# A change to a kernel

A Trainium2 kernel in raw Bass. Each change is traced through the code before it is run; then its result is given, and at the end why.

## The inputs

From the reference program:

~~~python
kernel_name = 'mk_dlrm_tower_d1_rec_r8_e66ad3'
~~~

The reference program's inputs, by name, type and shape:

~~~text
r_dense_features: float32 [2048, 128]
ids: int32 [2048, 26]
tbl_0: float32 [12500, 128]
tbl_1: float32 [1250, 128]
tbl_2: float32 [1250, 128]
tbl_3: float32 [1250, 128]
tbl_4: float32 [1000, 128]
tbl_5: float32 [1000, 128]
tbl_6: float32 [1250, 128]
tbl_7: float32 [12500, 128]
tbl_8: float32 [12500, 128]
tbl_9: float32 [125000, 128]
tbl_10: float32 [12500, 128]
tbl_11: float32 [1000, 128]
tbl_12: float32 [1250, 128]
tbl_13: float32 [1000, 128]
tbl_14: float32 [12500, 128]
tbl_15: float32 [12500, 128]
tbl_16: float32 [1000, 128]
tbl_17: float32 [1250, 128]
tbl_18: float32 [1000, 128]
tbl_19: float32 [12500, 128]
tbl_20: float32 [1000, 128]
tbl_21: float32 [1250, 128]
tbl_22: float32 [1000, 128]
tbl_23: float32 [1000, 128]
tbl_24: float32 [12500, 128]
tbl_25: float32 [1250, 128]
W_top1: float32 [607, 512]
b_top1: float32 [512]
W_top2: float32 [512, 256]
b_top2: float32 [256]
W_top3: float32 [256, 1]
~~~

## The kernel

This version passes the check below.

~~~python
from contextlib import ExitStack
import concourse.bass as bass
from concourse import mybir
F32 = mybir.dt.float32
I32 = mybir.dt.int32
U32 = mybir.dt.uint32
F32R = mybir.dt.float32r
ALU = mybir.AluOpType
ACT = mybir.ActivationFunctionType
B, D, F = 2048, 128, 26
C = F + 1
T = 128
PAIR = 2 * T
NP = B // PAIR
N1, N2 = 512, 256
QUAD = 4
GS = T // 4
BLK = 4 * C
BLKC = 4 * F
GB = 4
NG = GS // GB
HALF = C // 2
RPC = 9
KP = RPC * HALF
NCH = C * HALF // KP
M1, M2 = N1 // 128, N2 // 128
SEL = 7
VS = 1000
VC = -(-VS // 128)
VR = VS - 128 * (VC - 1)
STAGES = BLKC * GS // (VC * D)
RING = 3
EARLY = 2
NGATHER = F - SEL
QUADS = [range(k, min(k + QUAD, NGATHER)) for k in range(0, NGATHER, QUAD)]
NQ = len(QUADS)
HIGH = -(1 << 12)
def feature_order(sizes):
    last = [n for n in range(F) if sizes[n] == VS][-SEL:]
    return [n for n in range(F) if n not in last] + last
def pair_rows():
    rows = [C * p + k for p in range(C - 1) for k in range(HALF)]
    return rows + list(range(HALF, 2 * HALF))
PIECES = ((slice(0, 128), slice(0, VC - 1)), (slice(0, VR), slice(VC - 1, VC)))
def selections(q, first, second):
    n, early = NQ, 0 if first else EARLY if second else 1
    if not (first or second):
        q, n = q - 1, n - 1
        if q < 0:
            return range(0)
    return range(early + q * (SEL - early) // n, early + (q + 1) * (SEL - early) // n)
def program(nc, x_t, ids, ids_t, tables, w_dense, w_pairs, b1, w2, b2, w3, out):
    ctx = ExitStack()
    with ctx:
        def sb(name, shape, dt=F32):
            return ctx.enter_context(nc.sbuf_tensor(name, shape, dt))
        def ps(name):
            return ctx.enter_context(nc.psum_tensor(name, [128, 512], F32))
        def sem(name):
            return ctx.enter_context(nc.semaphore(name))
        square = nc.dram_tensor("square", (C * F, PAIR), F32, kind="Internal").ap()
        ident = sb("ident", [128, 128])
        index = [sb(f"index{a}", [T, F], I32) for a in range(2)]
        rows = [sb(f"rows{a}", [T, NGATHER, D]) for a in range(2)]
        feats = [sb(f"feats{a}", [D, GS, 4, C]) for a in range(2)]
        prods = [sb(f"prods{a}", [128, BLKC, GS]) for a in range(2)]
        piece = [prods[n].rearrange("p c g -> p (c g)")[:, k * VC * D:(k + 1) * VC * D]
                 .rearrange("p (c d) -> p c d", c=VC) for n in range(2) for k in range(STAGES)]
        masked = piece[-1]
        pairs = sb("pairs", [KP, NCH, PAIR])
        ids_all = sb("ids_all", [128, SEL, PAIR], I32)
        row_of = sb("row_of", [128, VC], I32)
        onehot = [sb(f"onehot{k}", [128, VC, PAIR], F32R) for k in range(RING)]
        high = [sb(f"high{k}", [128, VC, D], F32R) for k in range(SEL)]
        low = [sb(f"low{k}", [128, VC, D], F32R) for k in range(SEL)]
        dense = sb("dense", [D, B])
        h1 = sb("h1", [128, M1, PAIR])
        h2 = sb("h2", [128, M2, PAIR])
        wdense = sb("wdense", [D, 2, N1])
        wpairs = sb("wpairs", [KP, NCH, N1])
        w2s = sb("w2s", [128, M1, N2])
        w3s = sb("w3s", [128, M2])
        b1s = sb("b1s", [128, M1])
        b2s = sb("b2s", [128, M2])
        y = sb("y", [T, B // T])
        p_turn = [ps(f"p_turn{k}") for k in range(2)]
        p_gram = [ps(f"p_gram{k}") for k in range(2)]
        p_sel = [ps(f"p_sel{k}") for k in range(2)]
        p_mlp = ps("p_mlp")
        p_rows = ps("p_rows")
        def bank1(m, tail):
            return (p_turn + p_sel)[m] if tail else p_mlp
        def bank2(m, tail):
            return p_gram[m] if tail else p_mlp
        s_zero = sem("s_zero")
        s_ident = sem("s_ident")
        s_row_of = sem("s_row_of")
        s_rows_kept = sem("s_rows_kept")
        s_dense = sem("s_dense")
        s_weights = sem("s_weights")
        s_wdense = sem("s_wdense")
        s_table = [sem(f"s_table{k}") for k in range(SEL)]
        s_masked = sem("s_masked")
        s_high = sem("s_high")
        s_low = sem("s_low")
        s_index = [sem(f"s_index{a}") for a in range(2)]
        s_rows = [[sem(f"s_rows{a}_{q}") for q in range(NQ)] for a in range(2)]
        s_turned = sem("s_turned")
        s_feats = sem("s_feats")
        s_fdense = sem("s_fdense")
        s_ids_all = sem("s_ids_all")
        s_onehot = sem("s_onehot")
        s_sel = sem("s_sel")
        s_fsel = sem("s_fsel")
        s_gram = sem("s_gram")
        s_prods = sem("s_prods")
        s_stored = [sem(f"s_stored{a}") for a in range(2)]
        s_pairs = sem("s_pairs")
        s_last = [sem(f"s_last{c}") for c in range(NCH)]
        s_h1 = sem("s_h1")
        s_h1r = sem("s_h1r")
        s_h2 = sem("s_h2")
        s_h2r = sem("s_h2r")
        s_y = sem("s_y")
        s_yr = sem("s_yr")
        s_out = sem("s_out")
        s_passed = sem("s_passed")
        block = ctx.enter_context(nc.Block())
        @block.sync
        def _(sp):
            def load_index(i, a):
                sp.dma_start(index[a][:, :], ids[bass.ds((2 * i + a) * T, T), :]).then_inc(s_index[a], 16)
            def load_ids_all(i):
                src = ids_t[:, bass.ds(i * PAIR, PAIR)]
                src = src.rearrange("(o k) s -> o k s", o=1).to_broadcast([128, SEL, PAIR])
                sp.dma_start(ids_all[:, :, :], src).then_inc(s_ids_all, 16)
            def load_weights():
                sp.dma_start(wdense[:, :, :], w_dense.rearrange("a d n -> d a n")).then_inc(s_weights, 16)
                sp.dma_start(wpairs[:, :, :], w_pairs.rearrange("c p n -> p c n")).then_inc(s_weights, 16)
                sp.dma_start(w2s[:, :, :], w2.rearrange("(k p) n -> p k n", p=128)).then_inc(s_weights, 16)
                sp.dma_start(w3s[:, :], w3).then_inc(s_weights, 16)
                sp.dma_start(b1s[:, :], b1).then_inc(s_weights, 16)
                sp.dma_start(b2s[:, :], b2).then_inc(s_weights, 16)
            for a in range(2):
                load_index(0, a)
            for k in range(SEL):
                t = tables[F - 1 - k]
                whole = 128 * (VC - 1)
                raw = piece[k % STAGES]
                if k >= STAGES:
                    sp.wait_ge(s_low, 2 * (k - STAGES + 1))
                sp.dma_start(raw[:, 0:VC - 1, :], t[0:whole, :].rearrange("(c p) d -> p c d", p=128))\
                  .then_inc(s_table[k], 16)
                sp.dma_start(raw[0:VR, VC - 1, :], t[whole:VS, :]).then_inc(s_table[k], 16)
                if k == 0:
                    load_ids_all(0)
                if k == 1:
                    sp.dma_start(dense[:, 0:PAIR], x_t[:, 0:PAIR]).then_inc(s_dense, 16)
            def store(i, a, first=False):
                sp.wait_ge(s_prods, (2 * i + a + 1) * NG)
                sp.sem_inc(s_passed, 1)
                if a == 0 and not first:
                    sp.wait_ge(s_pairs, 64 * i)
                for j in range(4):
                    dst = square.rearrange("(f g) s -> f g s", g=F)
                    lo = a * T + j * GS
                    sp.dma_start(dst[:, :, lo:lo + GS], prods[a][C * j:C * j + C, F * j:F * j + F, :])\
                      .then_inc(s_stored[a], 16)
            def read_back(i, tiles, first=False):
                for a in tiles:
                    sp.wait_ge(s_stored[a], 64 * i + 64)
                    sp.sem_inc(s_passed, 1)
                if not first:
                    sp.wait_ge(s_h1, M1 * i)
                at, n = tiles[0] * T, len(tiles) * T
                for c in range(NCH):
                    done = s_last[c] if tiles == (1,) else s_pairs
                    k = min(RPC, C - 1 - c * RPC)
                    src = bass.AP(square.tensor, C * RPC * c * PAIR + at,
                                  [[C * PAIR, k], [PAIR, HALF], [1, n]])
                    sp.dma_start(pairs[0:k * HALF, c, at:at + n], src).then_inc(done, 16)
                src = bass.AP(square.tensor, HALF * PAIR + at, [[PAIR, HALF], [1, n]])
                sp.dma_start(pairs[KP - HALF:KP, NCH - 1, at:at + n], src).then_inc(done, 16)
            def pair(i, first=False, second=False, last=False):
                if not first:
                    store(i - 1, 1, first=second)
                    read_back(i - 1, (0, 1), first=second)
                if not last:
                    sp.wait_ge(s_onehot, SEL * (i + 1))
                    sp.sem_inc(s_passed, 1)
                    load_ids_all(i + 1)
                    sp.wait_ge(s_turned, NQ * (2 * i + 1))
                    sp.sem_inc(s_passed, 1)
                    load_index(i + 1, 0)
                if first:
                    sp.dma_start(dense[:, PAIR:B], x_t[:, PAIR:B]).then_inc(s_dense, 16)
                store(i, 0, first=first)
                if not last:
                    sp.wait_ge(s_turned, NQ * (2 * i + 2))
                    sp.sem_inc(s_passed, 1)
                    load_index(i + 1, 1)
                if first:
                    load_weights()
                if last:
                    read_back(i, (0,))
            pair(0, first=True)
            pair(1, second=True)
            with sp.Fori(2, NP - 1) as i:
                pair(i)
            pair(NP - 1, last=True)
            store(NP - 1, 1)
            read_back(NP - 1, (1,))
            sp.wait_ge(s_yr, NP + 1)
            sp.dma_start(out, y[:, :]).then_inc(s_out, 16)
            sp.wait_ge(s_out, 16)
        @block.gpsimd
        def _(pool):
            def pair(i, first=False):
                for a in range(2):
                    pool.wait_ge(s_index[a], 16 * (i + 1))
                    pool.sem_inc(s_passed, 1)
                    for q, quad in enumerate(QUADS):
                        if not first:
                            pool.wait_ge(s_turned, NQ * (2 * i - 2 + a) + q + 1)
                            pool.sem_inc(s_passed, 1)
                        for f in quad:
                            pool.indirect_dma_start(
                                out=rows[a][:, f, :], out_offset=None, in_=tables[f],
                                in_offset=bass.IndirectOffsetOnAxis(
                                    ap=index[a][:, f:f + 1].bitcast(U32), axis=0),
                            ).then_inc(s_rows[a][q], 16)
            pool.iota(row_of[:, :], pattern=[[128, VC]], base=0, channel_multiplier=1).then_inc(s_row_of, 1)
            pool.wait_ge(s_zero, 1)
            pool.affine_select(out=ident[:, :], in_=ident[:, :], compare_op=ALU.not_equal, fill=1.0,
                               base=0, pattern=[[-1, 128]], channel_multiplier=1).then_inc(s_ident, 1)
            pair(0, first=True)
            pair(1)
            with pool.Fori(2, NP) as i:
                pair(i)
        @block.tensor
        def _(pe):
            def turn(i, a, q, first=False):
                n = NQ * (2 * i + a) + q
                quad = QUADS[q]
                pe.wait_ge(s_rows[a][q], 16 * len(quad) * (i + 1))
                if not (first and a == 0 and q < 2):
                    pe.wait_ge(s_feats, n - 1)
                for k, f in enumerate(quad):
                    mm = pe.transpose(p_turn[(NQ * a + q) % 2][:, k * T:k * T + T], rows[a][:, f, :],
                                      ident[:, :])
                mm.then_inc(s_turned, 1)
            def select(i, k, first=False, second=False):
                n = SEL * i + k
                pe.wait_ge(s_onehot, n + 1)
                if first or second:
                    pe.wait_ge(s_high, 2 * (k + 1))
                    pe.wait_ge(s_low, 2 * (k + 1))
                if not (first and k < 2):
                    pe.wait_ge(s_fsel, n - 1 if SEL % 2 == 0 or k > 0 else n)
                for c in range(VC):
                    r = 128 if c < VC - 1 else VR
                    hot = onehot[k % RING][0:r, c, :]
                    for part in (high, low):
                        mm = pe.matmul(p_sel[k % 2][:, 0:PAIR], part[k][0:r, c, :], hot,
                                       start=(c == 0 and part is high),
                                       stop=(c == VC - 1 and part is low))
                mm.then_inc(s_sel, 1)
            def gram(i, a, banks):
                t = 2 * i + a
                if banks[0] == 0:
                    pe.wait_ge(s_feats, NQ * (t + 1))
                    pe.wait_ge(s_fsel, SEL * (i + 1))
                    pe.wait_ge(s_fdense, t + 1)
                for b in banks:
                    n = NG * t + b
                    if not (isinstance(n, int) and n < 2):
                        pe.wait_ge(s_prods, n - 1)
                    for k in range(GB):
                        group = feats[a][:, GB * b + k, :, :].rearrange("d j f -> d (j f)")
                        mm = pe.matmul(p_gram[b % 2][0:BLK, BLKC * k:BLKC * k + BLKC], group,
                                       feats[a][:, GB * b + k, :, 1:C], start=True, stop=True)
                    mm.then_inc(s_gram, 1)
            def layer1(i, m, first=False):
                if m >= 1:
                    pe.wait_ge(s_h1r, M1 * i + m)
                elif not first:
                    pe.wait_ge(s_yr, i)
                cols = slice(128 * m, 128 * m + 128)
                pe.matmul(bank1(m, False)[:, 0:PAIR], wdense[:, 0, cols], dense[:, bass.ds(i * PAIR, PAIR)],
                          start=True, stop=False)
                if m == 0:
                    pe.wait_ge(s_pairs, 64 * (i + 1))
                for c in range(NCH):
                    mm = pe.matmul(bank1(m, False)[:, 0:PAIR], wpairs[:, c, cols], pairs[:, c, :],
                                   start=False, stop=(c == NCH - 1))
                mm.then_inc(s_h1, 1)
            def layer1_dense(tile):
                for m in range(M1):
                    pe.matmul(bank1(m, True)[:, 0:T], wdense[:, 0, 128 * m:128 * m + 128],
                              dense[:, tile * T:tile * T + T], start=True, stop=False)
            def layer1_pairs(own, last=False):
                for c in range(NCH):
                    if last:
                        pe.wait_ge(s_last[c], 32 if c == NCH - 1 else 16)
                    elif c == 0:
                        pe.wait_ge(s_pairs, 64 * NP)
                    for m in range(M1):
                        mm = pe.matmul(bank1(m, True)[:, 0:T], wpairs[:, c, 128 * m:128 * m + 128],
                                       pairs[:, c, own], start=False, stop=(c == NCH - 1))
                        if c == NCH - 1:
                            mm.then_inc(s_h1, 1)
            def layer2(u, own, blocks=range(M2), tail=False):
                if not tail:
                    pe.wait_ge(s_h1r, M1 * (u + 1))
                for m in blocks:
                    if not tail and m >= 1:
                        pe.wait_ge(s_h2r, M2 * u + m)
                    for k in range(M1):
                        if tail and m == 0:
                            pe.wait_ge(s_h1r, M1 * u + k + 1)
                        mm = pe.matmul(bank2(m, tail)[:, 0:own.stop - own.start],
                                       w2s[:, k, 128 * m:128 * m + 128], h1[:, k, own],
                                       start=(k == 0), stop=(k == M1 - 1))
                    mm.then_inc(s_h2, 1)
            def layer3(u, own):
                for a in range(own.start // T, own.stop // T):
                    for k in range(M2):
                        if a == own.start // T and (k == 0 or own.stop - own.start == T):
                            pe.wait_ge(s_h2r, M2 * u + (k + 1 if own.stop - own.start == T else M2))
                        mm = pe.matmul(p_mlp[:, a:a + 1], h2[:, k, a * T:a * T + T], w3s[:, k:k + 1],
                                       start=(k == 0), stop=(k == M2 - 1))
                mm.then_inc(s_y, 1)
            both = slice(0, PAIR)
            def pair(i, first=False, second=False, last=False):
                if second:
                    gram(0, 1, range(NG))
                for q in range(NQ):
                    turn(i, 0, q, first)
                    if q < 2 and not (first or second):
                        gram(i - 1, 1, range(4 * q, 4 * q + 2))
                        if q == 0:
                            select(i, 0)
                        gram(i - 1, 1, range(4 * q + 2, 4 * q + 4))
                    for k in selections(q, first, second):
                        select(i, k, first, second)
                if second:
                    pe.wait_ge(s_weights, 96)
                    pe.wait_ge(s_wdense, 1)
                    pe.wait_ge(s_dense, 32)
                for q in range(NQ):
                    turn(i, 1, q, first)
                    if q < 2:
                        for b in range(4 * q, 4 * q + 4, 2):
                            if not first:
                                layer1(i - 1, b // 2, first=second)
                            gram(i, 0, (b, b + 1))
                    if first and q < EARLY:
                        select(1, q, second=True)
                    if q in (2, 3) and not (first or last):
                        layer2(i - 1, both, (q - 2,))
                    if q == NQ - 1 and not (first or last):
                        layer3(i - 1, both)
                    if q >= NQ - M2 and last:
                        layer2(i - 1, both, (q - NQ + M2,))
            pe.wait_ge(s_ident, 1)
            pair(0, first=True)
            pair(1, second=True)
            with pe.Fori(2, NP - 1) as i:
                pair(i)
            pair(NP - 1, last=True)
            gram(NP - 1, 1, range(NG))
            layer1_dense(2 * (NP - 1))
            layer3(NP - 2, both)
            layer1_pairs(slice(0, T))
            pe.wait_ge(s_prods, 2 * NP * NG)
            layer2(NP - 1, slice(0, T), tail=True)
            layer1_dense(2 * NP - 1)
            pe.wait_ge(s_yr, NP - 1)
            layer3(NP - 1, slice(0, T))
            layer1_pairs(slice(T, PAIR), last=True)
            layer2(NP, slice(T, PAIR), tail=True)
            pe.wait_ge(s_yr, NP)
            layer3(NP, slice(T, PAIR))
        @block.scalar
        def _(act):
            def keep(i, a, q, first=False):
                quad = QUADS[q]
                act.wait_ge(s_turned, NQ * (2 * i + a) + q + 1)
                dst = feats[a][:, :, :, 1 + quad[0]:1 + quad[-1] + 1].rearrange("d g j f -> d f j g")
                src = p_turn[(NQ * a + q) % 2][:, 0:len(quad) * T].rearrange("d (f j g) -> d f j g", j=4, g=GS)
                nc.scalar.activation(dst, src, ACT.Copy).then_inc(s_feats, 1)
            def high_bits(k):
                for m, (p, c) in enumerate(PIECES):
                    act.wait_ge(s_masked, 2 * k + m + 1)
                    nc.scalar.activation(high[k][p, c, :], masked[p, c, :], ACT.Copy).then_inc(s_high, 1)
            def keep_dense(i, a):
                src = dense[:, bass.ds((2 * i + a) * T, T)].rearrange("d (j g) -> d j g", j=4)
                nc.scalar.activation(feats[a][:, :, :, 0].rearrange("d g j -> d j g"), src,
                                     ACT.Copy).then_inc(s_fdense, 1)
            def keep_selected(i, k, first=False):
                f = C - 1 - k
                if k == 0 and not first:
                    act.wait_ge(s_gram, NG * 2 * i)
                act.wait_ge(s_sel, SEL * i + k + 1)
                for a in range(2):
                    src = p_sel[k % 2][:, a * T:a * T + T].rearrange("d (j g) -> d j g", j=4)
                    ins = nc.scalar.activation(feats[a][:, :, :, f].rearrange("d g j -> d j g"), src, ACT.Copy)
                ins.then_inc(s_fsel, 1)
            def keep_prods(i, a, banks, first=False):
                t = 2 * i + a
                if first and a == 1:
                    act.wait_ge(s_low, 2 * SEL)
                if banks[0] == 0 and not first:
                    act.wait_ge(s_stored[a], 64 * i)
                for b in banks:
                    act.wait_ge(s_gram, NG * t + b + 1)
                    src = p_gram[b % 2][0:BLK, 0:GB * BLKC].rearrange("p (g c) -> p c g", g=GB)
                    nc.scalar.activation(prods[a][0:BLK, :, GB * b:GB * b + GB], src, ACT.Copy)\
                      .then_inc(s_prods, 1)
            def pair(i, first=False, second=False):
                if not first:
                    act.wait_ge(s_gram, NG * (2 * i - 1))
                keep_dense(i, 0)
                if second:
                    keep_prods(0, 1, range(NG), first=True)
                for q in range(NQ):
                    keep(i, 0, q, first)
                    if not (first or second) and q < 2:
                        keep_prods(i - 1, 1, range(4 * q, 4 * q + 4))
                    if second and q == 0:
                        for k in range(EARLY):
                            keep_selected(i, k)
                    if q == 1 and not (first or second):
                        keep_selected(i, 0)
                    for k in selections(q, first, second):
                        if first and k + 2 < SEL:
                            high_bits(k + 2)
                        keep_selected(i, k, first)
                keep_dense(i, 1)
                for q in range(NQ):
                    keep(i, 1, q, first)
                    if q < 2:
                        keep_prods(i, 0, range(4 * q, 4 * q + 4), first=first)
            for k in range(2):
                high_bits(k)
            act.wait_ge(s_dense, 16)
            pair(0, first=True)
            act.wait_ge(s_dense, 32)
            pair(1, second=True)
            with act.Fori(2, NP) as i:
                pair(i)
            keep_prods(NP - 1, 1, range(NG))
        @block.vector
        def _(dve):
            def split(k):
                dve.wait_ge(s_table[k], 32)
                if k > 0:
                    dve.wait_ge(s_high, 2 * k)
                    dve.wait_ge(s_low, 2 * k)
                raw = piece[k % STAGES]
                for p, c in PIECES:
                    nc.vector.tensor_scalar(masked[p, c, :].bitcast(I32), raw[p, c, :].bitcast(I32),
                                            HIGH, None, ALU.bitwise_and).then_inc(s_masked, 1)
                dve.wait_ge(s_masked, 2 * (k + 1))
                for p, c in PIECES:
                    nc.vector.tensor_tensor(low[k][p, c, :], raw[p, c, :], masked[p, c, :],
                                            ALU.subtract).then_inc(s_low, 1)
            def make_onehot(i, k, first=False):
                if k == 0:
                    dve.wait_ge(s_ids_all, 16 * (i + 1))
                if k >= RING:
                    dve.wait_ge(s_sel, SEL * i + k - RING + 1)
                elif k == 0 and not first:
                    dve.wait_ge(s_sel, SEL * i)
                at = ids_all[:, k, :]
                at = bass.AP(at.tensor, at.offset, [list(at.ap[0]), [0, VC], [1, PAIR]])
                of = p_rows[:, 0:VC].bitcast(I32)
                of = bass.AP(of.tensor, of.offset, [list(of.ap[0]), [1, VC], [0, PAIR]])
                nc.vector.tensor_tensor(onehot[k % RING][:, :, :], at, of, ALU.is_equal).then_inc(s_onehot, 1)
            def relu1(u, own, m, tail=False):
                dve.wait_ge(s_h1, M1 * u + m + 1)
                nc.vector.tensor_scalar(h1[:, m, own], bank1(m, tail)[:, 0:own.stop - own.start],
                                        b1s[:, m:m + 1], 0.0, ALU.add, ALU.max).then_inc(s_h1r, 1)
            def relu2(u, own, m, tail=False):
                dve.wait_ge(s_h2, M2 * u + m + 1)
                nc.vector.tensor_scalar(h2[:, m, own], bank2(m, tail)[:, 0:own.stop - own.start],
                                        b2s[:, m:m + 1], 0.0, ALU.add, ALU.max).then_inc(s_h2r, 1)
            def result(u, tile, own):
                own = slice(own.start // T, own.stop // T)
                dve.wait_ge(s_y, u + 1)
                nc.vector.tensor_copy(y[:, bass.ds(tile, own.stop - own.start)], p_mlp[:, own])\
                         .then_inc(s_yr, 1)
            nc.vector.memset(ident[:, :], 0.0).then_inc(s_zero, 1)
            dve.wait_ge(s_row_of, 1)
            nc.vector.tensor_copy(p_rows[:, 0:VC].bitcast(I32), row_of[:, :]).then_inc(s_rows_kept, 1)
            dve.wait_ge(s_rows_kept, 1)
            for k in range(SEL):
                split(k)
                make_onehot(0, k, first=True)
            def pair(i, second=False, last=False):
                own = slice(0, PAIR)
                for k in range(RING, SEL):
                    make_onehot(i, k)
                if second:
                    dve.wait_ge(s_weights, 96)
                    nc.vector.tensor_tensor(wdense[:, 0, :], wdense[:, 0, :], wdense[:, 1, :], ALU.add)\
                             .then_inc(s_wdense, 1)
                for m in range(M1):
                    relu1(i - 1, own, m)
                    if m % 2 == 1 and not last:
                        make_onehot(i + 1, m // 2)
                for m in range(M2):
                    relu2(i - 1, own, m)
                result(i - 1, 2 * (i - 1), own)
                if not last:
                    for k in range(M1 // 2, RING):
                        make_onehot(i + 1, k)
            for k in range(RING):
                make_onehot(1, k)
            pair(1, second=True)
            with dve.Fori(2, NP - 1) as i:
                pair(i)
            pair(NP - 1, last=True)
            for a in range(2):
                own = slice(a * T, a * T + T)
                for m in range(M1):
                    relu1(NP - 1 + a, own, m, tail=True)
                for m in range(M2):
                    relu2(NP - 1 + a, own, m, tail=True)
                result(NP - 1 + a, 2 * (NP - 1) + a, own)
def kernel(**inputs):
    import numpy as np
    import concourse.bacc as bacc
    from concourse.bass_utils import run_bass_kernel_spmd
    w1 = np.asarray(inputs["W_top1"])
    order = feature_order([inputs[f"tbl_{n}"].shape[0] for n in range(F)])
    place = [0] + [1 + n for n in order]
    f, g = np.triu_indices(C, k=1)
    row_of = {(int(p), int(q)): D + n for n, (p, q) in enumerate(zip(f, g))}
    rows = [row_of[tuple(sorted((place[r // F], place[r % F + 1])))] for r in pair_rows()]
    ids = np.asarray(inputs["ids"])[:, order]
    arrays = {
        "in_x_t": np.ascontiguousarray(np.asarray(inputs["r_dense_features"]).T),
        "in_ids": np.ascontiguousarray(ids),
        "in_ids_t": np.ascontiguousarray(ids.T[:F - 1 - SEL:-1]),
        "in_w_dense": np.ascontiguousarray(np.stack([w1[0:D], w1[D + len(f):]])),
        "in_w_pairs": np.ascontiguousarray(w1[rows].reshape(NCH, KP, N1)),
        "in_b1": np.ascontiguousarray(np.asarray(inputs["b_top1"]).reshape(M1, 128).T),
        "in_w2": np.ascontiguousarray(inputs["W_top2"]),
        "in_b2": np.ascontiguousarray(np.asarray(inputs["b_top2"]).reshape(M2, 128).T),
        "in_w3": np.ascontiguousarray(np.asarray(inputs["W_top3"]).reshape(M2, 128).T),
    }
    for n in range(F):
        arrays[f"in_table_{n}"] = np.ascontiguousarray(inputs[f"tbl_{order[n]}"])
    nc = bacc.Bacc("TRN2", target_bir_lowering=False, num_devices=1)
    ap = {k: nc.dram_tensor(k, a.shape, mybir.dt.from_np(a.dtype), kind="ExternalInput").ap()
          for k, a in arrays.items()}
    out = nc.dram_tensor("out_y", (T, B // T), F32, kind="ExternalOutput").ap()
    program(nc, ap["in_x_t"], ap["in_ids"], ap["in_ids_t"], [ap[f"in_table_{n}"] for n in range(F)],
            ap["in_w_dense"], ap["in_w_pairs"], ap["in_b1"], ap["in_w2"], ap["in_b2"], ap["in_w3"],
            out)
    r = run_bass_kernel_spmd(nc, [arrays], core_ids=[0])
    return np.ascontiguousarray(r.results[0]["out_y"].T).reshape(B, 1)
~~~

## The check

Each version is built for the chip and then run in the instruction-level simulator with its race detector on. The run must end, and the outputs must be finite and agree with the reference within bounds. A version can fail by a data race, a semaphore race, a deadlock, NaN or inf, wrong values, a read of memory that it has not written, or a refusal by the build. The simulator fills memory that was never written with NaN and refuses most reads of bytes that still belong to an earlier tile.

## Change 1, to the kernel above

~~~diff
--- before.py
+++ after.py
@@ -15,10 +15,15 @@
 N1, N2 = 512, 256
 QUAD = 4
 GS = T // 4
-BLK = 4 * C
-BLKC = 4 * F
-GB = 4
+COLS = 2
+EACH = 4 // COLS
+WIDE = 128 // COLS
+BLK = EACH * C
+BLKC = EACH * F
+GB = 8
 NG = GS // GB
+NH = NG // 2
+RISE = WIDE * (COLS - 1) + BLK
 HALF = C // 2
 RPC = 9
 KP = RPC * HALF
@@ -28,7 +33,7 @@
 VS = 1000
 VC = -(-VS // 128)
 VR = VS - 128 * (VC - 1)
-STAGES = BLKC * GS // (VC * D)
+STAGES = 3
 RING = 3
 EARLY = 2
 NGATHER = F - SEL
@@ -64,9 +69,8 @@
         rows = [sb(f"rows{a}", [T, NGATHER, D]) for a in range(2)]
         feats = [sb(f"feats{a}", [D, GS, 4, C]) for a in range(2)]
         prods = [sb(f"prods{a}", [128, BLKC, GS]) for a in range(2)]
-        piece = [prods[n].rearrange("p c g -> p (c g)")[:, k * VC * D:(k + 1) * VC * D]
-                 .rearrange("p (c d) -> p c d", c=VC) for n in range(2) for k in range(STAGES)]
-        masked = piece[-1]
+        piece = [sb(f"piece{k}", [128, VC, D]) for k in range(STAGES)]
+        masked = sb("masked", [128, VC, D])
         pairs = sb("pairs", [KP, NCH, PAIR])
         ids_all = sb("ids_all", [128, SEL, PAIR], I32)
         row_of = sb("row_of", [128, VC], I32)
@@ -95,6 +99,7 @@
         s_zero = sem("s_zero")
         s_ident = sem("s_ident")
         s_row_of = sem("s_row_of")
+        s_clear = sem("s_clear")
         s_rows_kept = sem("s_rows_kept")
         s_dense = sem("s_dense")
         s_weights = sem("s_weights")
@@ -164,7 +169,8 @@
                 for j in range(4):
                     dst = square.rearrange("(f g) s -> f g s", g=F)
                     lo = a * T + j * GS
-                    sp.dma_start(dst[:, :, lo:lo + GS], prods[a][C * j:C * j + C, F * j:F * j + F, :])\
+                    at, part = WIDE * (j // EACH) + C * (j % EACH), F * (j % EACH)
+                    sp.dma_start(dst[:, :, lo:lo + GS], prods[a][at:at + C, part:part + F, :])\
                       .then_inc(s_stored[a], 16)
             def read_back(i, tiles, first=False):
                 for a in tiles:
@@ -267,7 +273,7 @@
                 mm.then_inc(s_sel, 1)
             def gram(i, a, banks):
                 t = 2 * i + a
-                if banks[0] == 0:
+                if 0 in banks:
                     pe.wait_ge(s_feats, NQ * (t + 1))
                     pe.wait_ge(s_fsel, SEL * (i + 1))
                     pe.wait_ge(s_fdense, t + 1)
@@ -276,9 +282,11 @@
                     if not (isinstance(n, int) and n < 2):
                         pe.wait_ge(s_prods, n - 1)
                     for k in range(GB):
-                        group = feats[a][:, GB * b + k, :, :].rearrange("d j f -> d (j f)")
-                        mm = pe.matmul(p_gram[b % 2][0:BLK, BLKC * k:BLKC * k + BLKC], group,
-                                       feats[a][:, GB * b + k, :, 1:C], start=True, stop=True)
+                        for tile in range(COLS):
+                            js = slice(EACH * tile, EACH * tile + EACH)
+                            group = feats[a][:, GB * b + k, js, :].rearrange("d j f -> d (j f)")
+                            mm = pe.matmul(p_gram[b % 2][WIDE * tile:WIDE * tile + BLK, BLKC * k:BLKC * k + BLKC], group,
+                                           feats[a][:, GB * b + k, js, 1:C], start=True, stop=True)
                     mm.then_inc(s_gram, 1)
             def layer1(i, m, first=False):
                 if m >= 1:
@@ -337,10 +345,10 @@
                 for q in range(NQ):
                     turn(i, 0, q, first)
                     if q < 2 and not (first or second):
-                        gram(i - 1, 1, range(4 * q, 4 * q + 2))
+                        gram(i - 1, 1, range(NH * q, NH * q + (NH + 1) // 2))
                         if q == 0:
                             select(i, 0)
-                        gram(i - 1, 1, range(4 * q + 2, 4 * q + 4))
+                        gram(i - 1, 1, range(NH * q + (NH + 1) // 2, NH * q + NH))
                     for k in selections(q, first, second):
                         select(i, k, first, second)
                 if second:
@@ -350,10 +358,10 @@
                 for q in range(NQ):
                     turn(i, 1, q, first)
                     if q < 2:
-                        for b in range(4 * q, 4 * q + 4, 2):
+                        for m in range(2 * q, 2 * q + 2):
                             if not first:
-                                layer1(i - 1, b // 2, first=second)
-                            gram(i, 0, (b, b + 1))
+                                layer1(i - 1, m, first=second)
+                            gram(i, 0, range(NH * m // 2, NH * (m + 1) // 2))
                     if first and q < EARLY:
                         select(1, q, second=True)
                     if q in (2, 3) and not (first or last):
@@ -362,6 +370,7 @@
                         layer3(i - 1, both)
                     if q >= NQ - M2 and last:
                         layer2(i - 1, both, (q - NQ + M2,))
+            pe.wait_ge(s_clear, 2)
             pe.wait_ge(s_ident, 1)
             pair(0, first=True)
             pair(1, second=True)
@@ -414,8 +423,8 @@
                     act.wait_ge(s_stored[a], 64 * i)
                 for b in banks:
                     act.wait_ge(s_gram, NG * t + b + 1)
-                    src = p_gram[b % 2][0:BLK, 0:GB * BLKC].rearrange("p (g c) -> p c g", g=GB)
-                    nc.scalar.activation(prods[a][0:BLK, :, GB * b:GB * b + GB], src, ACT.Copy)\
+                    src = p_gram[b % 2][0:RISE, 0:GB * BLKC].rearrange("p (g c) -> p c g", g=GB)
+                    nc.scalar.activation(prods[a][0:RISE, :, GB * b:GB * b + GB], src, ACT.Copy)\
                       .then_inc(s_prods, 1)
             def pair(i, first=False, second=False):
                 if not first:
@@ -426,7 +435,7 @@
                 for q in range(NQ):
                     keep(i, 0, q, first)
                     if not (first or second) and q < 2:
-                        keep_prods(i - 1, 1, range(4 * q, 4 * q + 4))
+                        keep_prods(i - 1, 1, range(NH * q, NH * q + NH))
                     if second and q == 0:
                         for k in range(EARLY):
                             keep_selected(i, k)
@@ -440,7 +449,7 @@
                 for q in range(NQ):
                     keep(i, 1, q, first)
                     if q < 2:
-                        keep_prods(i, 0, range(4 * q, 4 * q + 4), first=first)
+                        keep_prods(i, 0, range(NH * q, NH * q + NH), first=first)
             for k in range(2):
                 high_bits(k)
             act.wait_ge(s_dense, 16)
@@ -491,6 +500,8 @@
                 nc.vector.tensor_copy(y[:, bass.ds(tile, own.stop - own.start)], p_mlp[:, own])\
                          .then_inc(s_yr, 1)
             nc.vector.memset(ident[:, :], 0.0).then_inc(s_zero, 1)
+            for bank in p_gram:
+                nc.vector.memset(bank[:, :], 0.0).then_inc(s_clear, 1)
             dve.wait_ge(s_row_of, 1)
             nc.vector.tensor_copy(p_rows[:, 0:VC].bitcast(I32), row_of[:, :]).then_inc(s_rows_kept, 1)
             dve.wait_ge(s_rows_kept, 1)
~~~

### Trace

1. Hunks in diff order.
- Constants: `COLS=2`, `EACH=2`, `WIDE=64`, `BLK=54`, `BLKC=52`, `GB=8`, `NG=4`, `NH=2`, `RISE=118`. `STAGES` becomes a literal 3.
- `piece` and `masked` become their own SBUF tensors; `prods` shrinks through `BLKC`.
- A new semaphore `s_clear` appears.
- `store`: source partitions and columns of `prods` change.
- `gram`: the test is `0 in banks`, and there are two matmuls per group, at PSUM partitions 0 and 64 of `p_gram`.
- PE `pair`: bank ranges come from `NH`, and `layer1` takes `m` directly. PE also waits on `s_clear`.
- `keep_prods`: reads and writes 118 partitions; its bank ranges change.
- DVE: two memsets of `p_gram`.

2. Constants. `GS=32`, so `NG=32/8=4` and groups `8*b+k` run 0..31. One bank holds `GB*BLKC=8*52=416` fp32 columns, 1664 of 2048 bytes. The last matmul writes columns 364..415, inside one bank. `VC=8`, and the old `STAGES` was 104*32//1024=3, so the literal equals it.

3. Space. Old `prods` took 2*13312=26624 bytes per partition. New: 2*6656 + 3*4096 + 4096 = 29696, a growth of 3072. The full total: ident 512, index 208, rows 19456, feats 27648, prods 13312, piece and masked 16384, pairs 3072, ids_all 7168, row_of 32, onehot 24576, high and low 57344, dense 8192, h1 and h2 6144, wdense 4096, wpairs 6144, w2s 4096, and 96 for the small ones. That is 198480 bytes. The Trainium skill's SBUF page gives about 208 KiB usable, 212992 bytes. It fits by some 14 KiB.

4. `piece` contents. `raw[:, 0:VC-1, :]` and `raw[0:VR, VC-1, :]` are loaded, with `VR=104`. `split` reads through `PIECES`, exactly those two regions, and writes `masked` and `low` over the same regions. `select` reads `[0:r, c, :]` with r=104 for c=7. No unwritten row is read. Reuse at k=3 waits for `s_low` >= 2, after table 0's subtracts. `masked` at k waits for `s_high` >= 2k and `s_low` >= 2k. With aliasing gone, the remaining `s_low` wait in `keep_prods` is only stricter, and the DVE loop that meets it depends on `select` in `make_onehot(0,3)`, not on `prods`.

5. Matmul operands. For tile 0, `js=0:2`: `group` is [128,54], contiguous as j,f. Moving is [128,2,26], 52 columns. Output is partitions 0:54. For tile 1, `js=2:4`, output is partitions 64:118. Is a start at 64 legal? The TensorE page allows column positions at 0/32/64/96 following the output's start partition; 54 columns from 64 end at 117, inside the array. The operands are fp32 with K=128, and both tiles use the whole row range. The PSUM page permits different column tiles in one bank; its collision concerns different row tiles, and there are none here. This closes as legal, with only the automatic choice of column position resting on the builder.

6. Does one `start=True` destroy another result? The PSUM page says the flag clears bits, not data, in the bank across the quadrants written: 0..63 for tile 0 and 64..127 for tile 1. Each matmul is its own group (`start=True, stop=True`) on distinct columns or partitions, so nothing accumulates after a clear.

7. `keep_prods` reads `p_gram[b % 2][0:118, 0:416]`. Partitions 54..63 are not written by any gram matmul. Who writes them? `nc.vector.memset(bank[:, :], 0.0)` for both banks covers all 128 partitions, as fp32. Ordering: each memset adds 1 to `s_clear`; PE waits for 2 before any work; ACT waits for `s_gram >= NG*t+b+1`, which PE raises later. Thus ACT's read follows the memset through PE. The first `start` leaves the data there, so zero is read, finite. The gap lands in `prods` 54..63, which no DMA reads.

8. PSUM conflict of memset with others: `p_gram` is touched first by PE after `s_clear`. DVE later touches it only in the tail `relu2`. Between the memset and its DVE neighbours no bytes are shared: `ident`, then `p_rows`. `s_clear` has one incrementing engine and one wait on the final value 2.

9. `store` by hand. j=0: at 0, part 0. j=1: at 27, part 26. j=2: at 64, part 0. j=3: at 91, part 26. Last partition is 117, last column 51. Row in a tile is `27*jl+f`, column is `26*jl+g`, so these are the diagonal blocks. The sample is `32*j+g`, matching `lo`. Source shape [27,26,32] equals the destination. Four DMAs keep 64 per tile in `s_stored`.

10. `keep_prods` layout: source column `52*g+c` is viewed as p c g with g=8; destination `8b:8b+8`. Over b=0..3 this fills 32 groups. Banks alternate by b, and `NG` is even, so `n%2` equals `b%2`.

11. Bank reuse: bank use n needs evacuation n-2, that is `s_prods >= n-1`. For n=0,1 no wait; n=2 waits 1; n=4 waits 3. Correct. The first tile in PE: q=0 gives m=0 range(0,1), m=1 range(1,2); q=1 gives 2 and 3. `0 in banks` fires once per tile, at the range holding 0. `layer1` m runs 0,1,2,3 as before. For tile 1 in the loop: q=0 range(0,1), `select(i,0)`, range(1,2); q=1 range(2,3), range(3,4). Every bank appears once.

12. Could the new granularity deadlock PE and ACT? First pair: gram b=2 (n=2) waits `s_prods` 1, from ACT after `keep(0,1,0)`, whose turn PE already issued. PE's third turn waits for `keep(0,1,0)`, its fourth for `keep(0,1,1)`. ACT reaches that after banks 0 and 1, both issued by then. Pair 1: ACT waits `s_gram` 4, already met. PE b=2 of tile 1 waits `s_prods` 5; ACT gives it after `s_gram` 5. In the loop, ACT wants grams `4*(2i-1)+1..2` after `keep(i,0,0)`. PE issues them in q=0, and `select(i,0)` between them needs only old `s_fsel` and an early onehot. `keep_selected(i,0)` waits `s_gram >= 8i`, met after PE's q=1 range(3,4). Then `layer1(i-1,0)` waits `s_pairs`, fed by stores after `s_prods >= 8i`, all evacuated in ACT's first half. No cycle.

13. WAR on `feats`: ACT waits `NG*(2i-1)` before refilling buffer 0, which is every gram of tile 2i-2; `NG*2i` precedes buffer 1. `prods[a]` refills at bank 0 wait for `s_stored[a] >= 64*i`; `banks[0]` is `NH*q=0` for q=0, so the wait is still emitted. Tail: PE waits `2*NP*NG=64` before `layer2` overwrites `p_gram`; 16 tiles of 4 give 64.

14. Forecast. The riskiest new access is ACT's read of PSUM partitions 54..63; `memset(bank[:, :], 0.0)` together with `pe.wait_ge(s_clear, 2)` closes it. The second is the output at partition 64, legal by the column-tile rule. No fault remains, so the version should pass; the residual doubt is builder handling of column-tiled fp32 matmuls.

Verdict before the run: it passes the check (chance of passing: 88 in 100).

### Result

The version passed the check. It also gave the right result on a Trainium2 chip.

## Why change 1 passed

A near version read memory that it had not written, or went out of bounds:

~~~text
RuntimeError: Attempt to read data for psum tensor p_gram0 (id: 3) accessed memory that's partially uninitialized
~~~

From that version to this one:

~~~diff
--- before.py
+++ after.py
@@ -100,4 +100,5 @@
         s_ident = sem("s_ident")
         s_row_of = sem("s_row_of")
+        s_clear = sem("s_clear")
         s_rows_kept = sem("s_rows_kept")
         s_dense = sem("s_dense")
@@ -370,4 +371,5 @@
                     if q >= NQ - M2 and last:
                         layer2(i - 1, both, (q - NQ + M2,))
+            pe.wait_ge(s_clear, 2)
             pe.wait_ge(s_ident, 1)
             pair(0, first=True)
@@ -499,4 +501,6 @@
                          .then_inc(s_yr, 1)
             nc.vector.memset(ident[:, :], 0.0).then_inc(s_zero, 1)
+            for bank in p_gram:
+                nc.vector.memset(bank[:, :], 0.0).then_inc(s_clear, 1)
             dve.wait_ge(s_row_of, 1)
             nc.vector.tensor_copy(p_rows[:, 0:VC].bitcast(I32), row_of[:, :]).then_inc(s_rows_kept, 1)
~~~

The riskiest new access is ACT's single copy of `p_gram[b % 2][0:RISE, 0:GB * BLKC]`, partitions 0..117. The two matmuls per group write only 0..53 and 64..117 (`BLK` is 54, `WIDE` is 64), so partitions 54..63 never get a product.

`nc.vector.memset(bank[:, :], 0.0).then_inc(s_clear, 1)` writes them in both banks. `pe.wait_ge(s_clear, 2)` stands before all PE work, and ACT's first read waits on `s_gram`, so both memsets precede it. The PSUM page says that `start=True` clears bits, not data, and that unwritten partitions of a written quadrant keep their data. The zeros therefore last.

The near version lacks exactly the semaphore, the wait and the memsets. Its message calls `p_gram0` "partially uninitialized", which fits those ten partitions; it names no instruction, so the ACT copy is the likely reader.

The deciding rule, that no unwritten PSUM may be read, comes from the check and the message. The store takes rows from 0, 27, 64 and 91, each 27 long, so the gap never reaches `square`. Harm on a chip without the memsets is therefore unlikely, but not run.

The trace in hindsight. The forecast was right. Step 7 decided it: it found partitions 54..63 without a writer in `gram`, closed them with the memset, and ordered ACT's read through PE. The near version's failure supports that reasoning. Recounting gave the same values: 198480 bytes, 416 columns per bank, last stored partition 117, `s_prods` target 64, and the turn waits of 6 and 7 behind step 12. Step 5 left the column position at partition 64 to the builder, and step 14 kept that doubt; the build, the simulator and the chip run settle it for these fp32 operands.

To carry over. When matmul outputs are split over column tiles and one copy then evacuates the span between them, list the partitions no matmul writes, and find an initialising write that is ordered before the first copy.
